# A change to a kernel

A Trainium2 kernel in Tile for eight cores. Each change is traced through the code before it is run; then its result is given, and at the end why.

## The inputs

From the reference program:

~~~python
kernel_name = 'mk_adaln_ffn_d1_seqx_r8_67c5cd'
~~~

The reference program's inputs, by name, type and shape, before any split over the cores:

~~~text
x: bfloat16 [64, 32, 512]
cond_512: bfloat16 [64, 64]
L0_cond_weights: bfloat16 [4, 32, 32, 3]
L0_cond_biases: bfloat16 [4, 32]
L0_cond_mod_w: bfloat16 [4, 32, 64]
L0_cond_mod_b: bfloat16 [4, 32]
L0_ffn_lora_A: bfloat16 [8, 16, 512]
L0_ffn_lora_B: bfloat16 [8, 512, 16]
L0_ffn_W: bfloat16 [512, 512]
L0_ffn_bias: bfloat16 [512]
L0_ffn_lora_weights: bfloat16 [8]
~~~

## The kernel

This version passes the check below.

~~~python
import numpy as np
import ml_dtypes
from concourse import mybir
from concourse.libnrt import (TRN2_NUM_CORES_PER_NODE, PhysicalAddress,
                              get_dma_mask_from_physical, logical_to_physical_core_id)
BF = mybir.dt.bfloat16
F32 = mybir.dt.float32
NODE = TRN2_NUM_CORES_PER_NODE
ALU = mybir.AluOpType
ACTF = mybir.ActivationFunctionType
EPS = 1e-8 * 288.0
BLUR = (0.125, 0.375, 0.375, 0.125)
def input_shard_spec():
    sh = ("core_a", "core_b", "hbm")
    return {"x": (sh, None, None), "cond_512": (sh, None)}
def bc(ap, axis, n):
    v = ap.unsqueeze(axis)
    shape = list(v.shape)
    shape[axis] = n
    return v.broadcast_to(shape)
def _consts():
    e32 = np.eye(32)
    ca = np.zeros((4, 32, 8, 32))
    for m in range(8):
        for k in range(3):
            if 0 <= m - k < 4:
                ca[k, :, m, :] = BLUR[m - k] * e32
    cu = np.zeros((4, 32, 2, 3, 32))
    for p in range(2):
        for i in range(3):
            for k in range(3):
                j = k - p - 1 + 2 * i
                if 0 <= j < 4:
                    cu[k, :, p, i, :] = 2 * BLUR[j] * e32
    sel = np.zeros((128, 3, 112))
    delta = np.zeros((128, 8))
    for s in range(8):
        for t in range(3):
            sel[t, 0, t * 8 + s] = 1
            sel[125 + t, 1, 40 + t * 8 + s] = 1
        sel[3:, 0, 96 + s] = 1
        sel[:125, 1, 96 + s] = 1
        sel[:, 2, 96 + s] = 1
    for r in range(112):
        delta[r, r % 8] = 1
    pat = np.zeros((128, 44))
    pat[:, 0:20] = 2.0
    pat[:, 0] = pat[:, 19] = 1.75
    pat[:, 22] = 2.0
    pat[:, 24:40] = 1.0
    pat[:, 42] = 1.0
    bfl = ml_dtypes.bfloat16
    early = np.concatenate([ca.reshape(128, 256), cu.reshape(128, 192), pat], 1).astype(bfl)
    late = np.concatenate([sel.reshape(128, 336), delta], 1).astype(bfl)
    return early, late
def kernel(tc, ins, outs):
    nc = tc.nc
    x, style, out = ins["x"], ins["cond_512"], outs[0]
    cw, cbias = ins["L0_cond_weights"], ins["L0_cond_biases"]
    mw, mb = ins["L0_cond_mod_w"], ins["L0_cond_mod_b"]
    lA, lB = ins["L0_ffn_lora_A"], ins["L0_ffn_lora_B"]
    W, fbias, lw = ins["L0_ffn_W"], ins["L0_ffn_bias"], ins["L0_ffn_lora_weights"]
    np_early, np_late = _consts()
    NE, NL = np_early.shape[1], np_late.shape[1]
    d_early = nc.inline_tensor(np_early, name="k_early")
    d_late = nc.inline_tensor(np_late, name="k_late")
    outr = out.rearrange("(b s) c l -> (s c) b l", s=4)
    V, SC, G, PE, SP = nc.vector, nc.scalar, nc.gpsimd, nc.tensor, nc.sync
    with tc.sbuf_pool(name="sb", bufs=1) as sb, tc.psum_pool(name="ps", bufs=1) as pp:
        ps = [pp.tile([128, 512], F32, name=f"ps{i}") for i in range(8)]
        def T(name, shape, dt=BF):
            return sb.tile(shape, dt, name=name)
        def flat(ap):
            return ap.rearrange("p a s -> p (a s)")
        wl = T("wl", [128, 32, 3])
        mwn = T("mwn", [128, 64])
        styn = T("styn", [8, 64])
        mwT = T("mwT", [65, 4, 4, 32])
        styT = T("styT", [65, 8])
        early = T("early", [128, NE])
        late = T("late", [128, NL])
        xed = T("xed", [32, 8, 14])
        xst = T("xst", [96, 8, 518])
        wn = T("wn", [128, 4, 512])
        an = T("an", [128, 512])
        bn = T("bn", [128, 8, 4, 16])
        lwc = T("lwc", [128, 1])
        bcol = T("bcol", [32, 4])
        xn = T("xn", [128, 2, 512])
        mine = T("mine", [128, 2, 512])
        identt = T("identt", [128, 128])
        onesq = T("onesq", [128, 128])
        ident = identt[:]
        i32 = identt[0:32, 0:32]
        ca = early[0:96, 0:256]
        cu = early[0:96, 256:448].rearrange("p (q i m) -> p q i m", q=2, i=3)
        pat1, pat2 = early[0:32, 448:471], early[0:32, 472:492]
        epsc = T("epsc", [128, 2], F32)
        r2 = T("r2", [128, 8, 32])
        r0 = T("r0", [128, 7, 32])
        r1 = T("r1", [128, 10, 32])
        xe = T("xe", [32, 16, 8])
        y0 = T("y0", [32, 16, 8])
        zt = T("zt", [32, 24, 8])
        wq = T("wq", [32, 2, 16, 8])
        lmask = T("lmask", [128, 2, 2], F32)
        wt = T("wt", [96, 128])
        wtsq = T("wtsq", [96, 4, 4, 32])
        s32 = T("s32", [128, 4, 8], F32)
        s2 = T("s2", [128, 4, 8])
        sq = T("sq", [128, 4, 8], F32)
        d2 = T("d2", [128, 8], F32)
        g3 = T("g3", [128, 8], F32)
        g2 = T("g2", [128, 8], F32)
        g1 = T("g1", [128, 8], F32)
        sq10 = T("sq10", [128, 8], F32)
        E = T("E", [96, 2, 3, 4, 32])
        As = T("As", [128, 2, 2, 4, 32])
        Ap = T("Ap", [128, 2, 2, 4, 32])
        Bp = T("Bp", [128, 2, 2, 4, 32])
        Dp = T("Dp", [128, 2, 2, 4, 32])
        fw = T("fw", [32, 384])
        fu = T("fu", [32, 192])
        bf32 = T("bf32", [32, 4], F32)
        bq = T("bq", [32, 5, 8])
        sb1 = T("sb1", [32, 8], F32)
        be1 = T("be1", [32, 23, 8], F32)
        bq2 = T("bq2", [32, 20, 8])
        b3p = T("b3p", [32, 12, 8])
        tmp2 = T("tmp2", [32, 23, 8], F32)
        S = T("S", [112, 8, 32])
        SF = T("SF", [112, 512])
        lw2 = T("lw2", [128, 1], F32)
        FT = T("FT", [128, 4, 512])
        bo = T("bo", [128, 4, 128])
        bT = T("bT", [128, 512])
        q3c = T("q3c", [128, 2], F32)
        d3c = T("d3c", [128, 2], F32)
        yT = T("yT", [128, 2, 4, 128])
        wz = T("wz", [128, 128])
        pw, pq = ps[0], ps[1]
        ch = [ps[2], ps[3]]
        xr = x.rearrange("s c l -> c s l")
        Wr = W.rearrange("(b o) l -> o b l", o=128)
        def rr(t, b, n=4):
            return flat(t[:, b:b + n, :])
        def sc4(g, h, m):
            return bc(bc(g[:, 4 * h:4 * h + 4], 1, m), 3, 32)
        def msv(P, m):
            return P.rearrange("p (m s o) -> p m s o", m=m, s=4)
        def warm(n):
            for _ in range(n):
                PE.matmul(out=ps[7][:, 0:128], lhsT=wz[:], rhs=wz[:], start=True, stop=True)
        def ld_xst(h):
            for j in range(3):
                SP.dma_start(out=xst[32 * j:32 * j + 32, 4 * h:4 * h + 4, 4 - j:516 - j], in_=xr[:, 4 * h:4 * h + 4, :])
        def loads():
            V.memset(xst[:, :, 0:4], 0.0)
            V.memset(xst[:, :, 514:518], 0.0)
            SP.dma_start(out=mwn[:], in_=mw.rearrange("l c d -> (l c) d"))
            SP.dma_start(out=flat(wl[:]), in_=cw.rearrange("l o c k -> (l o) (c k)"))
            SP.dma_start(out=styn[:], in_=style[:, :])
            SP.dma_start(out=mwT[64:65], in_=bc(mb[:, :].unsqueeze(0), 2, 4))
            SP.dma_start(out=early[:], in_=d_early[:, :])
            SP.dma_start(out=bcol[:], in_=cbias.rearrange("l c -> c l"), allow_slow_non_contiguous=True)
            SP.dma_start(out=wn[:, :, 0:256], in_=Wr[:, :, 0:256])
            SP.dma_start(out=bn[:].rearrange("p n q r -> p n (q r)"), in_=lB.rearrange("n (p q) r -> p n (q r)", q=4))
            SP.dma_start(out=lwc[:], in_=bc(lw[:], 1, 16), allow_slow_non_contiguous=True)
            SP.dma_start(out=wn[:, :, 256:512], in_=Wr[:, :, 256:512])
            SP.dma_start(out=an[:], in_=lA.rearrange("n r l -> (n r) l"))
            ld_xst(0)
            SP.dma_start(out=late[:], in_=d_late[:, :])
            SP.dma_start(out=SF[104:112, :], in_=fbias[:].partition_broadcast(8))
            ld_xst(1)
            SP.dma_start(out=xn[:], in_=x.rearrange("(b s) c l -> (s c) b l", s=4))
        def early_consts():
            V.memset(wz[:], 0.0)
            V.memset(onesq[:], 1.0)
            V.memset(epsc[:], EPS)
            V.memset(styT[:], 1.0)
            SC.activation(epsc[:, 1:2], epsc[:, 0:1], ACTF.Sqrt)
            G.affine_select(out=identt[:], in_=onesq[:], pattern=[[-1, 128]], compare_op=ALU.is_equal, fill=0.0,
                            base=0, channel_multiplier=1)
            V.memset(r2[:], 0.0)
            V.memset(r0[:], 0.0)
            V.memset(r1[:], 0.0)
            G.dma_start(out=xed[:, :, 0:7], in_=xr[:, :, 0:7], allow_slow_non_contiguous=True)
            G.dma_start(out=xed[:, :, 7:14], in_=xr[:, :, 505:512], allow_slow_non_contiguous=True)
            V.memset(xe[:], 0.0)
            V.memset(y0[:], 0.0)
            V.memset(zt[:], 0.0)
            V.memset(wq[:], 0.0)
            V.memset(lmask[:], 1.0)
            V.memset(lmask[0:3, 0, 0:1], 0.0)
            V.memset(lmask[:, 1, 1:2], 0.0)
            V.memset(lmask[0:125, 1, 1:2], 1.0)
        def style_a():
            for i, P, eng in ((0, ps[1], V.tensor_copy), (1, ps[3], SC.copy)):
                PE.matmul(out=P[0:64, 0:64], lhsT=mwn[:], rhs=ident[:, 64 * i:64 * i + 64], start=True, stop=True)
                eng(mwT[0:64, 2 * i:2 * i + 2], bc(P[0:64, 0:64].rearrange("p (l c) -> p l c", l=2), 2, 4))
        def style_b():
            PE.matmul(out=ps[2][0:64, 0:8], lhsT=styn[:], rhs=ident[0:8, 0:8], start=True, stop=True)
            V.tensor_copy(styT[0:64, :], ps[2][0:64, 0:8])
        def wtrans():
            for k in range(3):
                PE.matmul(out=pw[32 * k:32 * k + 32, 0:128], lhsT=wl[:, :, k], rhs=ident, start=True, stop=True)
            V.tensor_copy(wt[:], pw[0:96, 0:128])
            SC.activation(wtsq[:], bc(wt[:].rearrange("p (l c) -> p l c", l=4), 2, 4), ACTF.Square)
        def r2copy():
            for a in range(4):
                V.tensor_copy(r2[32 * a:32 * a + 32, a:a + 3, :], wl[64:96].rearrange("p c k -> p k c"))
        def r0copy():
            for a in range(4):
                G.tensor_copy(r0[32 * a:32 * a + 32, a + 1:a + 4, :], wl[0:32].rearrange("p c k -> p k c"))
        def style_s():
            for l in range(4):
                PE.matmul(out=ps[6][:, 160 + 8 * l:168 + 8 * l], lhsT=mwT[:, l].rearrange("p r c -> p (r c)"), rhs=styT[:],
                          start=True, stop=True)
            SC.activation(flat(s2[:]), ps[6][:, 160:192], ACTF.Square)
            SC.copy(flat(s32[:]), ps[6][:, 160:192])
        def demod():
            for l in range(4):
                PE.matmul(out=pq[:, 192 + 8 * l:200 + 8 * l], lhsT=wtsq[:, l].rearrange("p r c -> p (r c)"),
                          rhs=s2[0:96, l, :], start=True, stop=True)
            SC.activation(flat(sq[:]), pq[:, 192:224], ACTF.Sqrt, bias=epsc[:, 0:1])
            V.reciprocal(d2[:], sq[:, 2])
        def g21():
            G.tensor_tensor(g3[:], s32[:, 3], d2[:], ALU.mult)
            G.tensor_tensor(g2[:], s32[:, 2], s32[:, 1], ALU.mult)
            G.tensor_tensor(sq10[:], sq[:, 1], sq[:, 0], ALU.mult)
        def amat():
            for m in range(2):
                PE.matmul(out=pw[:, 128 + 32 * m:160 + 32 * m], lhsT=ca[:, 128 * m:128 * m + 128],
                          rhs=wt[:, 96:128], start=True, stop=True)
        def r1mat():
            pr = ps[5]
            for a in range(4):
                p, o = ((1, 0), (0, 1), (1, 1), (0, 2))[a]
                for i in range(3):
                    c = 32 * (i + o)
                    PE.matmul(out=pr[32 * a:32 * a + 32, c:c + 32], lhsT=cu[:, p, i, :], rhs=wt[:, 32:64], start=True, stop=True)
            for a in range(4):
                o = (0, 1, 1, 2)[a]
                SC.copy(r1[32 * a:32 * a + 32, 2 + o:5 + o, :], pr[32 * a:32 * a + 32, 32 * o:32 * o + 96].rearrange("p (b o) -> p b o", b=3))
        def fwmat():
            pf = ps[4]
            for m in range(6):
                PE.matmul(out=pf[0:32, 32 * m:32 * m + 32], lhsT=ca[:, 32 * m:32 * m + 32], rhs=wt[:, 96:128],
                          start=True, stop=True)
            for k in range(3):
                PE.matmul(out=pf[0:32, 192 + 64 * k:256 + 64 * k], lhsT=wl[:, :, k],
                          rhs=ident.rearrange("p (l z) -> p l z", l=2)[:, :, 0:32], start=True, stop=True)
            SC.copy(fw[:], pf[0:32, 0:384])
        def w02(l, k):
            c = 192 + 64 * k + 32 * (l == 2)
            return fw[:, c:c + 32]
        U = {(1, 0): 0, (1, 1): 32, (0, 0): 64, (1, 2): 96, (0, 1): 128, (0, 2): 160}
        def uf(p, i):
            return fu[:, U[p, i]:U[p, i] + 32]
        def fumat():
            pf, c = ps[5], 320
            for b in range(4):
                lo, hi = (32 if b == 3 else 0), (32 if b == 0 else 64)
                PE.matmul(out=pf[0:32, c:c + hi - lo], lhsT=r1[:, b + 2, :], rhs=ident[:, lo:hi], start=True, stop=True)
                c += hi - lo
            SC.copy(fu[:], pf[0:32, 320:512])
        pa = pw[:, 128:192].rearrange("p (m o) -> p m o", m=2)
        def asmul(h):
            V.tensor_tensor(As[:, h], bc(pa, 2, 4), sc4(s32[:, 3], h, 2), ALU.mult)
        def apmul(h):
            V.tensor_tensor(Ap[:, h], As[:, h], sc4(d2, h, 2), ALU.mult)
        def bmm(h):
            P, a0, a1 = ch[h], flat(Ap[:, h, 0]), flat(Ap[:, h, 1])
            PE.matmul(out=P[:, 0:128], lhsT=rr(r2, 0), rhs=a0, start=True, stop=True)
            PE.matmul(out=P[:, 128:256], lhsT=rr(r2, 4), rhs=a0, start=True, stop=False)
            PE.matmul(out=P[:, 128:256], lhsT=rr(r2, 0), rhs=a1, start=False, stop=True)
        def bmul(h):
            V.tensor_tensor(Bp[:, h], msv(ch[h][:, 0:256], 2), sc4(g2, h, 2), ALU.mult)
        def dmm(h):
            P, b0, b1 = ch[h], flat(Bp[:, h, 0]), flat(Bp[:, h, 1])
            PE.matmul(out=P[:, 0:128], lhsT=rr(r1, 2), rhs=b0, start=True, stop=False)
            PE.matmul(out=P[:, 0:128], lhsT=rr(r1, 0), rhs=b1, start=False, stop=True)
            PE.matmul(out=P[:, 128:256], lhsT=rr(r1, 6), rhs=b0, start=True, stop=False)
            PE.matmul(out=P[:, 128:256], lhsT=rr(r1, 4), rhs=b1, start=False, stop=True)
        def dmul(h):
            V.tensor_tensor(Dp[:, h], msv(ch[h][:, 0:256], 2), sc4(g1, h, 2), ALU.mult)
        def emm(h):
            P, d0, d1 = ch[h], flat(Dp[:, h, 0]), flat(Dp[:, h, 1])
            PE.matmul(out=P[0:96, 0:128], lhsT=rr(r0, 1, 3), rhs=d0, start=True, stop=True)
            PE.matmul(out=P[0:96, 128:256], lhsT=rr(r0, 4, 3), rhs=d0, start=True, stop=False)
            PE.matmul(out=P[0:96, 128:256], lhsT=rr(r0, 0, 3), rhs=d1, start=False, stop=True)
            PE.matmul(out=P[0:96, 256:384], lhsT=rr(r0, 3, 3), rhs=d1, start=True, stop=True)
        def emul(h):
            V.tensor_tensor(E[:, h], msv(ch[h][0:96, 0:384], 3), sc4(s32[0:96, 0], h, 3), ALU.mult)
        pe, psS = ps[5], ps[5]
        def xemul():
            G.tensor_tensor(xe[:, 1:15], xed[:].rearrange("p s q -> p q s"), bc(s32[0:32, 0], 1, 14), ALU.mult)
        def bias_a():
            G.tensor_copy(bf32[:], bcol[:])
        def bias_b():
            G.tensor_tensor(bq[:, 0:4], sq[0:32], bc(bf32[:], 2, 8), ALU.mult)
            G.tensor_copy(bq[:, 4], sq[0:32, 3])
            G.tensor_tensor(y0[:, 15, :], bq[:, 0], g1[0:32], ALU.mult)
            G.tensor_tensor(sb1[:], s32[0:32, 2], bc(bf32[:, 1], 1, 8), ALU.mult)
        def bias_c():
            G.tensor_tensor(be1[:], bc(sb1[:], 1, 23), bc(pat1, 2, 8), ALU.mult)
            G.tensor_tensor(bq2[:], bc(bq[:, 2], 1, 20), bc(pat2, 2, 8), ALU.mult)
            G.tensor_copy(b3p[:], bc(bq[:, 3], 1, 12))
        def d3col():
            for q in range(4):
                G.tensor_copy(q3c[32 * q:32 * q + 32], sq[32 * q:32 * q + 32, 3].rearrange("p (h s) -> p h s", h=2)[:, :, q])
        def edge0():
            o = pe[0:32, 0:96]
            PE.matmul(out=o, lhsT=i32, rhs=bc(bq[:, 0], 1, 12), start=True, stop=False)
            for k in range(3):
                PE.matmul(out=o.rearrange("p (w u s) -> p w u s", w=2, s=8), lhsT=w02(0, k),
                          rhs=xe[:].rearrange("p (w u) s -> p w u s", w=2)[:, :, k:k + 6, :], start=False, stop=(k == 2))
        def edge0m():
            V.tensor_tensor(y0[:, 1:13], pe[0:32, 0:96].rearrange("p (u s) -> p u s", s=8), bc(g1[0:32], 1, 12), ALU.mult)
        pz = pe[0:32, 128:128 + 184].rearrange("p (z s) -> p z s", s=8)
        def edge1():
            pz5 = pe[0:32, 128:128 + 160].rearrange("p (w u q s) -> p w u q s", w=2, u=5, q=2)
            for p in range(2):
                for i in range(3):
                    rhs = y0[:, 0:14].rearrange("p (w u) s -> p w u s", w=2)[:, :, i:i + 5, :]
                    PE.matmul(out=pz5[:, :, :, p, :], lhsT=uf(p, i), rhs=rhs, start=(i == 0), stop=(i == 2))
            for i in range(3):
                PE.matmul(out=pz[:, 20:23], lhsT=uf(0, i), rhs=y0[:, 13:16], start=(i == 0), stop=(i == 2))
        def edge1m():
            V.tensor_tensor(tmp2[:], pz, bc(g2[0:32], 1, 23), ALU.mult)
            V.tensor_tensor(zt[:, 1:24], tmp2[:], be1[:], ALU.add)
        def edge2():
            o = pe[0:32, 320:480]
            PE.matmul(out=o, lhsT=i32, rhs=flat(bq2[:]), start=True, stop=False)
            for k in range(3):
                rhs = zt[:].rearrange("p (w u) s -> p w u s", w=2)[:, :, k:k + 8, :]
                PE.matmul(out=o[:, 0:128].rearrange("p (w u s) -> p w u s", w=2, s=8), lhsT=w02(2, k), rhs=rhs, start=False, stop=False)
            for k in range(3):
                PE.matmul(out=o[:, 144:152], lhsT=w02(2, k), rhs=zt[:, 23], start=False, stop=(k == 2))
        def edge2m():
            V.tensor_tensor(wq[:, :, 1:11].rearrange("p q h s -> p h q s"),
                            pe[0:32, 320:480].rearrange("p (h q s) -> p h q s", q=2, s=8),
                            bc(bc(g3[0:32], 1, 2), 1, 10), ALU.mult)
        def edge3():
            PE.matmul(out=psS[0:96, 0:32], lhsT=flat(b3p[:]), rhs=i32, start=True, stop=False)
            for m in range(6):
                PE.matmul(out=psS[0:96, 0:32], lhsT=flat(wq[:, m % 2, m // 2:m // 2 + 12]), rhs=fw[:, 32 * m:32 * m + 32],
                          start=False, stop=(m == 5))
            PE.matmul(out=psS[96:112, 0:32], lhsT=flat(bq[:, 3:5]), rhs=i32, start=True, stop=False)
            for m in range(6):
                PE.matmul(out=psS[96:104, 0:32], lhsT=wq[:, 0, 10], rhs=fw[:, 32 * m:32 * m + 32], start=False, stop=(m == 5))
        def smul():
            V.tensor_tensor(S[:], bc(psS[0:112, 0:32], 1, 8), bc(late[0:112, 336:344], 2, 32), ALU.mult)
        def lora_a():
            G.tensor_scalar(lw2[:], lwc[:], 2.0, None, ALU.mult)
        def lora_b():
            SC.copy(bo[:].rearrange("p q (n r) -> p q n r", n=8), bn[:].rearrange("p n q r -> p q n r"))
        def lora_c():
            for q in range(4):
                PE.matmul(out=ps[1][:].rearrange("p (o q) -> p o q", q=4)[:, :, q], lhsT=bo[:, q], rhs=ident, start=True, stop=True)
            SC.activation(bT[:], ps[1][:], ACTF.Copy, scale=lw2[:, 0:1])
        FB = (6, 7, 4, 0)
        def ftr(lb):
            pf = ps[FB[lb]]
            for ob in range(4):
                PE.matmul(out=pf[:, 128 * ob:128 * ob + 128], lhsT=wn[:, ob, 128 * lb:128 * lb + 128], rhs=ident,
                          start=(ob == 0), stop=False, skip_group_check=True)
        def flora(lb):
            PE.matmul(out=ps[FB[lb]][:], lhsT=an[:, 128 * lb:128 * lb + 128], rhs=bT[:], start=False, stop=True, skip_group_check=True)
        def fevac(lb, eng=None):
            (eng or SC.copy)(FT[:, lb], ps[FB[lb]][:])
        def sfmat(lb):
            i = (0, 2, 2, 1)[lb]
            PE.matmul(out=ps[1][0:104, :], lhsT=late[:, 112 * i:112 * i + 104], rhs=FT[:, lb], start=(lb == 0), stop=(lb == 3))
        def sfevac():
            SC.copy(SF[0:104, :], ps[1][0:104, :])
        CB = ((6, 7), (2, 3))
        def conv(h, j):
            P = ps[CB[h][j]]
            for i in range(2):
                lb = 2 * j + i
                for s in range(4):
                    o = P[:, 128 * i + 32 * s:128 * i + 32 * s + 32]
                    for g in range(3):
                        PE.matmul(out=o, lhsT=xst[:, 4 * h + s, 128 * lb + 3 * g:128 * lb + 3 * g + 128],
                                  rhs=E[:, h, g, s, :], start=(i == 0 and s == 0 and g == 0), stop=(g == 2),
                                  skip_group_check=True)
        def yevac(h, j, eng):
            P = ps[CB[h][j]]
            if eng == "D":
                V.tensor_tensor(yT[:, h, 2 * j:2 * j + 2], P[:, 0:256].rearrange("p (b q) -> p b q", b=2),
                                bc(lmask[:, j], 2, 128), ALU.mult)
            else:
                for i in range(2):
                    SC.activation(yT[:, h, 2 * j + i], P[:, 128 * i:128 * i + 128], ACTF.Copy, scale=lmask[:, j, i:i + 1])
        PB = (4, 0)
        def ffn(h, j, last=False):
            PO = ps[PB[h]]
            for lb in (2 * j, 2 * j + 1):
                PE.matmul(out=PO[:], lhsT=yT[:, h, lb], rhs=FT[:, lb], start=(lb == 0), stop=(last and lb == 3))
        def ffn_s(h, last=False):
            PE.matmul(out=ps[PB[h]][:], lhsT=flat(S[:, 4 * h:4 * h + 4]), rhs=SF[:], start=False, stop=last)
        def final(h):
            V.scalar_tensor_tensor(mine[:, h], ps[PB[h]][:], d3c[:, h:h + 1], xn[:, h], ALU.mult, ALU.add)
        ET = mybir.EngineType
        with tc.manual_schedule(engines={ET.PE, ET.DVE, ET.Activation, ET.Pool, ET.SP}):
            loads()
            early_consts()
            warm(15)
            style_a()
            warm(3)
            wtrans()
            style_b()
            warm(3)
            style_s()
            r2copy()
            r0copy()
            bias_a()
            warm(6)
            amat()
            asmul(0)
            asmul(1)
            demod()
            warm(3)
            r1mat()
            xemul()
            g21()
            fwmat()
            ftr(0)
            apmul(0)
            V.reciprocal(g1[:], sq10[:])
            apmul(1)
            bmm(0)
            ftr(1)
            bias_b()
            lora_b()
            lora_a()
            bias_c()
            d3col()
            bmul(0)
            bmm(1)
            bmul(1)
            fumat()
            dmm(0)
            edge0()
            lora_c()
            dmul(0)
            edge0m()
            dmm(1)
            ftr(2)
            dmul(1)
            emm(0)
            ftr(3)
            flora(0)
            fevac(0)
            emul(0)
            emm(1)
            emul(1)
            flora(1)
            fevac(1)
            edge1()
            edge1m()
            conv(0, 0)
            flora(2)
            fevac(2)
            flora(3)
            fevac(3)
            conv(0, 1)
            yevac(0, 0, "D")
            edge2()
            edge2m()
            sfmat(0)
            sfmat(1)
            ffn(0, 0)
            edge3()
            yevac(0, 1, "D")
            smul()
            sfmat(2)
            sfmat(3)
            sfevac()
            V.reciprocal(d3c[:], q3c[:])
            ffn(0, 1)
            conv(1, 0)
            ffn_s(0, True)
            conv(1, 1)
            yevac(1, 0, "A")
            final(0)
            ffn(1, 0)
            yevac(1, 1, "A")
            ffn_s(1)
            ffn(1, 1, True)
            final(1)
        recvS = [T(f"recvS{b}", [128, 3, 512]) for b in range(2)]
        recvX = [T(f"recvX{b}", [128, 2, 4, 256]) for b in range(2)]
        allr = [r[:] for r in recvS + recvX]
        with tc.collective(replica_groups=[list(range(8))], shared_outs=allr, sems=6) as cc:
            for arm in tc.SwitchCoreId([mybir.EngineType.Pool], n=NODE):
                log = arm.logical
                rank = log % 8
                flag = arm.node_id_4 & 1
                root = PhysicalAddress.from_phys(logical_to_physical_core_id(log - rank, flag, trn_type="TRN2"))
                mask = get_dma_mask_from_physical(arm.pa.phys, root.phys)
                kw = dict(pid=root.pnc, routing_id=root.rid, dma_engine_mask=mask)
                if 0 < rank < 4:
                    for b in range(2):
                        cc.remote_dma(recvS[b][:, rank - 1], mine[:, b], remote_sem=cc.sems[b], **kw)
                elif rank >= 4:
                    for b in range(2):
                        for c in range(2):
                            cc.remote_dma(recvX[b][:, c, rank - 4], mine[:, b, 256 * c:256 * c + 256],
                                          remote_sem=cc.sems[2 + 2 * b + c], **kw)
                else:
                    cc.wait_entry_barrier(synchronizes=allr)
                    def total(lo, hi):
                        return sum(bin(get_dma_mask_from_physical(
                            logical_to_physical_core_id(log + r, flag, trn_type="TRN2"), root.phys)).count("1")
                            for r in range(lo, hi))
                    for b in range(2):
                        cc.wait_inc(cc.sems[b], total(1, 4), acquire=[recvS[b][:]])
                        for c in range(2):
                            cc.wait_inc(cc.sems[2 + 2 * b + c], total(4, 8), acquire=[recvX[b][:, c]])
        pid = SP.partition_id()
        with tc.If(pid == 0):
            def st_own(b):
                SP.dma_start(out=outr[:, b], in_=mine[:, b])
            def st_s(b):
                SP.dma_start(out=outr[:, b + 2:b + 8:2], in_=recvS[b][:])
            def st_x(b, c):
                SP.dma_start(out=outr[:, b + 8:16:2, 256 * c:256 * c + 256], in_=recvX[b][:, c])
            st_own(0)
            st_s(0)
            st_own(1)
            st_x(0, 0)
            st_s(1)
            st_x(0, 1)
            st_x(1, 0)
            st_x(1, 1)
~~~

## The check

Each version is built for the chip and then run in the instruction-level simulator with its race detector on. The run must end, and the outputs must be finite and agree with the reference within bounds. A version can fail by a data race, a semaphore race, a deadlock, NaN or inf, wrong values, a read of memory that it has not written, or a refusal by the build. The simulator fills memory that was never written with NaN and refuses most reads of bytes that still belong to an earlier tile. Tile gives a tile its slot at its first write; tiles of one tag take their slots in the order in which the code first writes them, while other ready work may be reordered; a deadlock over slots is found when the kernel is built.

## Change 1, to the kernel above

~~~diff
--- before.py
+++ after.py
@@ -115,7 +115,7 @@
         g1 = T("g1", [128, 8], F32)
         sq10 = T("sq10", [128, 8], F32)
         E = T("E", [96, 2, 3, 4, 32])
-        As = T("As", [128, 2, 2, 4, 32])
+        As = T("As", [128, 2, 4, 32])
         Ap = T("Ap", [128, 2, 2, 4, 32])
         Bp = T("Bp", [128, 2, 2, 4, 32])
         Dp = T("Dp", [128, 2, 2, 4, 32])
@@ -158,16 +158,14 @@
             V.memset(xst[:, :, 0:4], 0.0)
             V.memset(xst[:, :, 514:518], 0.0)
             SP.dma_start(out=mwn[:], in_=mw.rearrange("l c d -> (l c) d"))
+            SP.dma_start(out=styn[:], in_=style[:, :])
             SP.dma_start(out=flat(wl[:]), in_=cw.rearrange("l o c k -> (l o) (c k)"))
-            SP.dma_start(out=styn[:], in_=style[:, :])
             SP.dma_start(out=mwT[64:65], in_=bc(mb[:, :].unsqueeze(0), 2, 4))
             SP.dma_start(out=early[:], in_=d_early[:, :])
-            SP.dma_start(out=bcol[:], in_=cbias.rearrange("l c -> c l"), allow_slow_non_contiguous=True)
+            SP.dma_start(out=bn[:].rearrange("p n q r -> p n (q r)"), in_=lB.rearrange("n (p q) r -> p n (q r)", q=4))
             SP.dma_start(out=wn[:, :, 0:256], in_=Wr[:, :, 0:256])
-            SP.dma_start(out=bn[:].rearrange("p n q r -> p n (q r)"), in_=lB.rearrange("n (p q) r -> p n (q r)", q=4))
             SP.dma_start(out=lwc[:], in_=bc(lw[:], 1, 16), allow_slow_non_contiguous=True)
             SP.dma_start(out=wn[:, :, 256:512], in_=Wr[:, :, 256:512])
-            SP.dma_start(out=an[:], in_=lA.rearrange("n r l -> (n r) l"))
             ld_xst(0)
             SP.dma_start(out=late[:], in_=d_late[:, :])
             SP.dma_start(out=SF[104:112, :], in_=fbias[:].partition_broadcast(8))
@@ -184,8 +182,10 @@
             V.memset(r2[:], 0.0)
             V.memset(r0[:], 0.0)
             V.memset(r1[:], 0.0)
+            G.dma_start(out=an[:], in_=lA.rearrange("n r l -> (n r) l"))
             G.dma_start(out=xed[:, :, 0:7], in_=xr[:, :, 0:7], allow_slow_non_contiguous=True)
             G.dma_start(out=xed[:, :, 7:14], in_=xr[:, :, 505:512], allow_slow_non_contiguous=True)
+            G.dma_start(out=bcol[:], in_=cbias.rearrange("l c -> c l"), allow_slow_non_contiguous=True)
             V.memset(xe[:], 0.0)
             V.memset(y0[:], 0.0)
             V.memset(zt[:], 0.0)
@@ -205,10 +205,11 @@
             for k in range(3):
                 PE.matmul(out=pw[32 * k:32 * k + 32, 0:128], lhsT=wl[:, :, k], rhs=ident, start=True, stop=True)
             V.tensor_copy(wt[:], pw[0:96, 0:128])
-            SC.activation(wtsq[:], bc(wt[:].rearrange("p (l c) -> p l c", l=4), 2, 4), ACTF.Square)
+            wv = bc(wt[:].rearrange("p (l c) -> p l c", l=4), 2, 4)
+            V.tensor_tensor(wtsq[:], wv, wv, ALU.mult)
         def r2copy():
             for a in range(4):
-                V.tensor_copy(r2[32 * a:32 * a + 32, a:a + 3, :], wl[64:96].rearrange("p c k -> p k c"))
+                SC.copy(r2[32 * a:32 * a + 32, a:a + 3, :], wl[64:96].rearrange("p c k -> p k c"))
         def r0copy():
             for a in range(4):
                 G.tensor_copy(r0[32 * a:32 * a + 32, a + 1:a + 4, :], wl[0:32].rearrange("p c k -> p k c"))
@@ -216,8 +217,8 @@
             for l in range(4):
                 PE.matmul(out=ps[6][:, 160 + 8 * l:168 + 8 * l], lhsT=mwT[:, l].rearrange("p r c -> p (r c)"), rhs=styT[:],
                           start=True, stop=True)
+            SC.copy(flat(s32[:]), ps[6][:, 160:192])
             SC.activation(flat(s2[:]), ps[6][:, 160:192], ACTF.Square)
-            SC.copy(flat(s32[:]), ps[6][:, 160:192])
         def demod():
             for l in range(4):
                 PE.matmul(out=pq[:, 192 + 8 * l:200 + 8 * l], lhsT=wtsq[:, l].rearrange("p r c -> p (r c)"),
@@ -225,8 +226,8 @@
             SC.activation(flat(sq[:]), pq[:, 192:224], ACTF.Sqrt, bias=epsc[:, 0:1])
             V.reciprocal(d2[:], sq[:, 2])
         def g21():
-            G.tensor_tensor(g3[:], s32[:, 3], d2[:], ALU.mult)
             G.tensor_tensor(g2[:], s32[:, 2], s32[:, 1], ALU.mult)
+        def sq10mul():
             G.tensor_tensor(sq10[:], sq[:, 1], sq[:, 0], ALU.mult)
         def amat():
             for m in range(2):
@@ -266,9 +267,13 @@
             SC.copy(fu[:], pf[0:32, 320:512])
         pa = pw[:, 128:192].rearrange("p (m o) -> p m o", m=2)
         def asmul(h):
-            V.tensor_tensor(As[:, h], bc(pa, 2, 4), sc4(s32[:, 3], h, 2), ALU.mult)
+            V.tensor_tensor(As[:], bc(pa, 2, 4), sc4(s32[:, 3], h, 2), ALU.mult)
         def apmul(h):
-            V.tensor_tensor(Ap[:, h], As[:, h], sc4(d2, h, 2), ALU.mult)
+            if h == 0:
+                V.tensor_tensor(Ap[:, 0], As[:], sc4(d2, 0, 2), ALU.mult)
+                V.tensor_tensor(g3[:], s32[:, 3], d2[:], ALU.mult)
+            else:
+                V.tensor_tensor(Ap[:, h], bc(pa, 2, 4), sc4(g3, h, 2), ALU.mult)
         def bmm(h):
             P, a0, a1 = ch[h], flat(Ap[:, h, 0]), flat(Ap[:, h, 1])
             PE.matmul(out=P[:, 0:128], lhsT=rr(r2, 0), rhs=a0, start=True, stop=True)
@@ -354,7 +359,7 @@
         def lora_a():
             G.tensor_scalar(lw2[:], lwc[:], 2.0, None, ALU.mult)
         def lora_b():
-            SC.copy(bo[:].rearrange("p q (n r) -> p q n r", n=8), bn[:].rearrange("p n q r -> p q n r"))
+            V.tensor_copy(bo[:].rearrange("p q (n r) -> p q n r", n=8), bn[:].rearrange("p n q r -> p q n r"))
         def lora_c():
             for q in range(4):
                 PE.matmul(out=ps[1][:].rearrange("p (o q) -> p o q", q=4)[:, :, q], lhsT=bo[:, q], rhs=ident, start=True, stop=True)
@@ -408,72 +413,73 @@
             early_consts()
             warm(15)
             style_a()
+            warm(1)
+            style_b()
             warm(3)
             wtrans()
-            style_b()
-            warm(3)
+            warm(2)
             style_s()
             r2copy()
             r0copy()
-            bias_a()
+            g21()
             warm(6)
             amat()
             asmul(0)
-            asmul(1)
             demod()
-            warm(3)
+            warm(2)
             r1mat()
+            bias_a()
+            sq10mul()
             xemul()
-            g21()
             fwmat()
-            ftr(0)
             apmul(0)
-            V.reciprocal(g1[:], sq10[:])
             apmul(1)
             bmm(0)
-            ftr(1)
-            bias_b()
             lora_b()
             lora_a()
+            fumat()
+            bmul(0)
+            V.reciprocal(g1[:], sq10[:])
+            bias_b()
             bias_c()
             d3col()
-            bmul(0)
             bmm(1)
+            lora_c()
             bmul(1)
-            fumat()
             dmm(0)
+            ftr(0)
             edge0()
-            lora_c()
             dmul(0)
             edge0m()
             dmm(1)
-            ftr(2)
             dmul(1)
-            emm(0)
-            ftr(3)
+            ftr(1)
             flora(0)
             fevac(0)
+            emm(0)
             emul(0)
+            flora(1)
+            fevac(1)
+            ftr(2)
             emm(1)
             emul(1)
-            flora(1)
-            fevac(1)
+            ftr(3)
+            flora(2)
+            fevac(2)
             edge1()
             edge1m()
-            conv(0, 0)
-            flora(2)
-            fevac(2)
             flora(3)
             fevac(3)
+            conv(0, 0)
+            edge2()
             conv(0, 1)
+            edge2m()
             yevac(0, 0, "D")
-            edge2()
-            edge2m()
             sfmat(0)
             sfmat(1)
-            ffn(0, 0)
             edge3()
             yevac(0, 1, "D")
+            ffn(0, 0)
             smul()
             sfmat(2)
             sfmat(3)
~~~

### Trace

1. The diff, hunk by hunk.
- `As` shrinks from [128,2,2,4,32] to [128,2,4,32].
- Loads: `styn` goes before `wl`; `bn` takes `bcol`'s place; `bcol` and `an` leave the SP queue.
- `early_consts`: `an` and `bcol` are loaded by `G.dma_start`.
- `wtrans`: `wtsq` is made by `V.tensor_tensor(wtsq[:], wv, wv, ALU.mult)`. `r2copy` moves to `SC.copy`.
- `style_s`: `s32` is evacuated before `s2`, both from ps[6].
- `g21` keeps only `g2`; `sq10mul` is a new function.
- `asmul` writes all of `As`; `apmul(0)` also makes `g3` on Vector; `apmul(1)` reads `pa` (ps[0]) and `g3`.
- `lora_b` moves to Vector.
- The schedule is reordered: `style_b`, `ftr`, `flora`, `fumat`, `lora_c`, the edge steps, `ffn(0, 0)` and others.

2. `As` shape. `pa` is `pw[:, 128:192]` as [128,2,32], and `bc(pa, 2, 4)` gives [128,2,4,32]. `sc4(s32[:, 3], 0, 2)` takes columns 0:4, giving [128,2,4] and then [128,2,4,32]. `As[:]` matches. `Ap[:, 0]` is [128,2,4,32] and matches too. Does anything still index `As[:, h]`? The only uses are in `asmul` and `apmul`, both rewritten, so no stale index is left.

3. `g3`. Its users are now `apmul(1)` through `sc4(g3, h, 2)` and, late, `edge2m`. Its writer is `V.tensor_tensor(g3[:], s32[:, 3], d2[:], ALU.mult)` in `apmul(0)`. The schedule has `demod()`, which writes `d2`, then `apmul(0)`, then `apmul(1)`. Algebra for h=1: old value pa·s32[3]·d2, new value pa·(s32[3]·d2), with one bf16 rounding fewer.

4. Does `pa` still live in ps[0] at `apmul(1)`? Writers of ps[0] are `wtrans` (columns 0:128), `amat` (128:192), `ftr(3)` and `flora(3)` through `FB = (6, 7, 4, 0)`, and `ffn(1, …)` and `ffn_s(1)`. The earliest later writer is `ftr(3)`, placed after `emul(1)`. The read comes first in the written order, and that overwrite is a tracked dependence. One PSUM input and one SBUF input on Vector is legal: the Trainium skill's PSUM page limits a Vector instruction to at most one tensor input from PSUM.

5. `sq10` and `g1`. `sq10mul()` stands after `demod()`, which writes `sq`. `V.reciprocal(g1[:], sq10[:])` stands after `bmul(0)`. The readers of `g1` are `bias_b` (`y0[:, 15, :]`), `dmul` and `edge0m`, and the reciprocal is listed directly before `bias_b()`. `g2` is written in `g21()` after `style_s()`, before `bmul(0)`. `bf32` is written by `bias_a()` and read first in `bias_b()`. `xemul()` comes after `style_s` and ahead of `edge0`. All are written before read.

6. Can the Pool and Vector queues wait on each other in a cycle? Pool order: g2, bf32, sq10, xe, lw2, `bias_b`. Vector order: As, d2, Ap[0], g3, Ap[1], bo, Bp[0], g1. g1 needs sq10, which needs `sq` from Scalar, which needs `demod`'s matmuls, which need `wtsq` (Vector, early) and `s2`. `bias_b` needs g1. Each wait points to an instruction written earlier, and each engine issues in that written order, so no cycle exists.

7. `wtsq` on Vector: both inputs are the same view of `wt`, starting at partition 0, so the two-quadrant hang cannot arise. Shape is [96,4,4,32] on all three operands. `r2copy` on Scalar reads `wl[64:96]` and writes `r2[32a:32a+32]`. First trip: partitions 0–31, blocks 0–2; last: 96–127, blocks 3–5. `V.memset(r2[:], 0.0)` comes earlier in the text, so the copies are ordered after it. Input and output starts are quadrant multiples; a single input moving to another quadrant is the same movement that Vector made before. The skill states no rule against it for Scalar, and Scalar has its own SBUF read and write ports.

8. `lora_b` on Vector copies SBUF to SBUF with the operands as before; `bn` is loaded on SP before it. `lora_c` reads `bo` later, and `lw2` from `lora_a` is also earlier. Its bank ps[1] last held `demod`'s 192:224, which Scalar read into `sq` long before.

9. DMA moves. `an` is first read in `flora(0)`, `bcol` in `bias_a`; both loads sit in `early_consts`. Plain copies from Pool are legal. `styn` still precedes `style_b`, and `styT` gets its ones from `V.memset(styT[:], 1.0)` before that.

10. `style_b` moved ahead of `wtrans`: it uses ps[2][0:64,0:8] and `ident`. The next user of ps[2] is `bmm(0)`, after its copy to `styT`. `style_s` reads `mwT` (rows 0:64 from `style_a`, row 64 by DMA) and `styT` afterwards.

11. FFN transposes. Question: does any `start=True` fall between `ftr(lb)` and `flora(lb)` in the same bank, clearing its bits?
- lb=0, ps[6]: between lie edge0 (ps[5]), dmm(1) (ps[3]) and ftr(1) (ps[7]). None touches ps[6]; `style_s` was long finished.
- lb=1, ps[7]: flora(0) (ps[6]) and emm(0) (ps[2]) lie between. All `warm` calls, which write ps[7], end before `r1mat`.
- lb=2, ps[4]: emm(1) (ps[3]) and ftr(3) (ps[0]). `fwmat`'s content was copied to `fw` before.
- lb=3, ps[0]: flora(2) (ps[4]) and edge1 (ps[5]).
Accumulation stays whole in all four.

12. Bank ps[5]. Order now: r1mat, fumat (320:512), edge0 (0:96), edge0m, edge1 (128:312), edge1m, edge2 (320:480), edge2m, edge3 (0:32). `fumat` reads `r1` blocks 2–5 after Scalar's copies, and 320+32+64+64+32 = 512 ends at the bank edge. `fu` is copied before edge2 overwrites 320:480. Each accumulation group closes before the next `start=True`, and edge2m is written before edge3. edge2 needs `zt` from edge1m and `bq2` from `bias_c`, both earlier.

13. Conv and FFN. `conv(0, 0)` writes ps[6] after `fevac(0)`; `conv(0, 1)` writes ps[7] after `fevac(1)`. `emul(0)` made `E[:, 0]` earlier. `ffn(0, 0)` opens ps[4] after `fevac(2)` and reads `yT` blocks 0 and 1 from `yevac(0, 0)`. Nothing else starts in ps[4] until `final(0)`. `sfmat` uses ps[1] after `bT` was evacuated, with FT[0..3] complete before the four calls.

14. Space: `As` gets smaller and no tile is added. The collective and the stores are untouched.

15. Weighing. No read precedes its writer, no open group loses its bits, no queue cycle exists, and the arithmetic is equal up to rounding. The riskiest new access is `apmul(1)` reading `pa` and `g3` late; it is closed by `g3` being written in `apmul(0)` and by `ftr(3)` standing after `emul(1)`. A small doubt stays on the Scalar copy across quadrants. The forecast is a pass.

Verdict before the run: it passes the check (chance of passing: 90 in 100).

### Result

The version passed the check.

## Why change 1 passed

A near version read memory that it had not written, or went out of bounds:

~~~text
concourse.bass_interp.WorkerFailure: Worker process crashed during simulation: 1 (exit code 1), 2 (exit code 1), 5 (exit code 1), 7 (exit code 1), 8 (exit code 1)
Worker 1 raised RuntimeError: Attempt to read data for sbuf tensor sq_139 (id: 37) accessed memory that's uninitialized
(The other workers' errors are in this exception's `raised`, and on stderr.)
~~~

From that version to this one:

~~~diff
--- before.py
+++ after.py
@@ -228,4 +228,5 @@
         def g21():
             G.tensor_tensor(g2[:], s32[:, 2], s32[:, 1], ALU.mult)
+        def sq10mul():
             G.tensor_tensor(sq10[:], sq[:, 1], sq[:, 0], ALU.mult)
         def amat():
@@ -429,4 +430,5 @@
             r1mat()
             bias_a()
+            sq10mul()
             xemul()
             fwmat()
@@ -436,10 +438,10 @@
             lora_b()
             lora_a()
+            fumat()
+            bmul(0)
+            V.reciprocal(g1[:], sq10[:])
             bias_b()
             bias_c()
             d3col()
-            fumat()
-            bmul(0)
-            V.reciprocal(g1[:], sq10[:])
             bmm(1)
             lora_c()
~~~

The rule, from the code and the message, is that a read must be traced after its writer: a read placed earlier gets no dependence on that write. The easiest place to break is `sq10`. The change moved `g21()` up behind `r0copy()`, ahead of `demod()`, whose `SC.activation(flat(sq[:]), …)` is the only writer of `sq`.

In the near version `g21` still held `G.tensor_tensor(sq10[:], sq[:, 1], sq[:, 0], ALU.mult)`, so Pool read `sq` before anything wrote it. The message names `sq_139` as uninitialized; that this product is the reader follows from the code, since no other read of `sq` precedes `demod()`'s write of it. Here `def sq10mul():` cuts the product out, and the call `sq10mul()` after `r1mat()` stands behind `demod()`. What stays in `g21` reads only `s32`, written by `style_s()`. In the kernel before the change, `g21()` came after `demod()`.

The near version had a second misorder of the same kind: `V.reciprocal(g1[:], sq10[:])` followed `bias_b()`, which reads `g1[0:32]`. The run stopped on `sq`, so that fault alone is not run. Now the reciprocal stands directly before `bias_b()`, and `dmul` and `edge0m` come later.

The trace in hindsight. The forecast was right. Step 5 decided it: `sq10mul()` after `demod()`, and the `g1` reciprocal directly before `bias_b()`. Step 15 called `apmul(1)` the riskiest access, while the near run points to the `sq` and `g1` order that step 5 closed. Step 6 rests on each engine issuing in written order, taken from `tc.manual_schedule` and not proved by a printed line. The pass settles step 15's doubt about the Scalar copy across quadrants for the build and simulator only; on a chip it is not run.

To carry over. When a hand-ordered schedule moves a helper call earlier, check every operand of every instruction inside the helper against its writer's place in the written order, then repeat for readers of what a delayed instruction writes.
